# A change to a kernel

A Trainium2 kernel in raw Bass. Each change is traced through the code before it is run; then its result is given, and at the end why.

## The inputs

The reference program's inputs, by name, type and shape:

~~~text
L0_attn_hidden_states: float32 [4, 1024, 256]
L0_attn_Wqa: float32 [256, 192]
L0_attn_Wqb: float32 [192, 2048]
L0_attn_Wkva: float32 [256, 128]
L0_attn_Wkvb: float32 [64, 3072]
L0_attn_Wo: float32 [2048, 256]
L0_ffn_gate_w: float32 [16, 256]
L0_ffn_w_gate_up: float32 [16, 256, 352]
L0_ffn_w_down: float32 [16, 176, 256]
L0_ffn_shared_gate_up: float32 [256, 704]
L0_ffn_shared_down: float32 [352, 256]
~~~

## The kernel

This version passes the check below. Parts that the changes do not touch are left out, as marked.

~~~python
from collections import namedtuple
from contextlib import ExitStack
import numpy as np
import concourse.bass as bass
from concourse import mybir
ALU = mybir.AluOpType
ACT = mybir.ActivationFunctionType
AX_X = mybir.AxisListType.X
F32, F16, BF16 = mybir.dt.float32, mybir.dt.float16, mybir.dt.bfloat16
I32, U32 = mybir.dt.int32, mybir.dt.uint32
ds = bass.ds
P = 128
B, S, D = 4, 1024, 256
H, QL, NOPE, ROPE, VD = 16, 192, 64, 64, 128
C = 64
HD = NOPE + ROPE
TB = S // P
NT = B * TB
KD = D // P
NQ = H * HD
E, I_E, TOPK = 16, 176, 2
SI = 2 * I_E
# ... lines 23 to 42 left out
KS = 3
# ... lines 44 to 70 left out
def side_jobs():
    order = []
    for t in range(-2, NT + 2):
        jobs = [(name, tile) for name, tile in (("lat", t + 2), ("pe0", t + 2), ("pe1", t + 2), ("q0", t + 2), ("q1", t + 2),
                                                ("gate", t - 2), ("up", t - 2), ("out", t - 1), ("down", t - 2)) if has(tile)]
# ... lines 76 to 81 stand in the diff
    def __init__(self, eng, sem, per, first):
        self.eng, self.sem, self.per, self.first, self.n = eng, sem, per, first, 0
    def do(self, ins, after_wait=None):
        self.n += 1
        assert self.n <= self.per
        ins.then_inc(self.sem, 1)
        self.eng.wait_ge(self.sem, self.first(self.per, self.n))
        if after_wait is not None:
            after_wait(self.eng)
def build(nc, x, wqaT, wqb_peT, wqb_nopeT, wkva, wkT, wvT, wo, gateT, wgu, wd, wsg, wsd,
# ... lines 92 to 94 left out
    with ctx:
        def sb(name, shape, dt):
            return ctx.enter_context(nc.sbuf_tensor(name, shape, dt))
        def sem(name):
            return ctx.enter_context(nc.semaphore(name))
# ... lines 100 to 117 left out
        wq, wout, wsg_sb, wsd_sb = (weights[:, a:a + n].rearrange("p (s k n) -> p s k n", s=2, k=sh[1])
# ... lines 119 to 123 left out
        amax = sb("amax", [P, 8], F32)
# ... lines 125 to 132 left out
        amax_o = sb("amax_o", [P, 8], F32)
# ... lines 134 to 139 left out
        xT = sb("xT", [P, 3, 2, KD, P], F16)
        NPE = (H + 1) * ROPE
# ... lines 142 to 144 left out
        qs = work[:, 2 * NPE:2 * NPE + H * HD].bitcast(F16).rearrange("p (s h d) -> p s h d", s=2, h=H)
        ks_sb = sb("ks_sb", [P, KS, 2, HD], F16)
# ... lines 147 to 177 left out
        s_ps = ctx.enter_context(nc.psum_tensor("s_ps", [P, 4, 512], F32))
        t_ps = ctx.enter_context(nc.psum_tensor("t_ps", [P, 2, 512], F32))
        of_ps = ctx.enter_context(nc.psum_tensor("of_ps", [P, 2, 512], F32))
        o_ps, f_ps = of_ps[:, 0, :], of_ps[:, 1, :]
# ... lines 182 to 188 stand in the diff
                   o_evs o_ready hi_o lo_o oT_in ln2_done x2T_in gate_done hi_h lo_h hT_in
                   lg_done top_s ix_ready pick_s mask_ready slot_s slot_done dense_done
# ... lines 191 to 193 left out
        s = namedtuple("Signals", names)(*(sem(n) for n in names))
        w_gu = [sem(f"gate_up_in{k}") for k in range(KD)]
        xin = [sem(f"x_in{k}") for k in range(XS)]
        k_in = [sem(f"keys_in{k}") for k in range(KS)]
        x1_in = [sem(f"x1_in{k}") for k in range(2)]
        xn_s = [sem(f"xn_made{k}") for k in range(2)]
# ... lines 200 to 205 stand in the diff
        gb = wd_sb[:, :, :, :, :].rearrange("p k e s j -> p (k e s j)").bitcast(F32)
        def cut(view, at, *shape):
            n = int(np.prod(shape))
            v = view[:, at:at + n]
# ... lines 210 to 217 stand in the diff
        r_out, at = cut(gb, at, H // 2, D)
        r_wsg, at = cut(gb, at, KD, 2 * SI)
        r_wr, at = cut(gb, at, KD, E)
        r_wsd, _ = cut(oT[:, :, :, :].rearrange("p a k n -> p (a k n)").bitcast(F32), 0, 3, D)
        r_wq = work[:, 0:KD * (NQ + 2 * C)].rearrange("p (k n) -> p k n", k=KD)
        QLB = QL - P
# ... lines 224 to 236 stand in the diff
        d_raw = gb.rearrange("p (k e j) -> p k e j", k=2, e=E)
        gu_w, d_w = work[:, NPE:NPE + 2 * I_E], work[:, NPE + 2 * I_E:NPE + 2 * I_E + D]
        SPLIT_STEPS = 3 * KD
        E4 = 4
        PIECES = [(ga[:, n * E4 * 2 * I_E:(n + 1) * E4 * 2 * I_E], P) for n in range(KD * E // E4)]
# ... lines 242 to 267 left out
        CT = 2
        CB = 8
        NC = NT // CT
        c_in = [carve(q_mem if q < CB // 2 else work, (q % (CB // 2)) * TOPK * CT * D, (TOPK, CT, D), F32)[0] for q in range(CB)]
# ... lines 272 to 292 left out
        w_k = xn[:, 2 * NT:4 * NT].rearrange("p (t k) -> p t k", k=TOPK)
        early_pe = [qT[:, k, :, :].rearrange("p a n -> p (a n)").bitcast(F32)[:, 0:NPE].rearrange("p (h r) -> p h r", r=ROPE)
# ... lines 295 to 300 stand in the diff
        @block.sync
# ... lines 302 to 309 stand in the diff
            load(r_pe[0:QLB, 1, :], wqb_peT[P:QL, :], s.w_a)
            for k in range(XS):
                load(x_sb[:, k, :], x[k * P:(k + 1) * P, :], xin[k])
            load(r_wvT, wvT, s.w_o)
            load(r_wo, wo.rearrange("(h d) n -> d h n", d=VD), s.w_o)
# ... lines 315 to 317 left out
            def load_x(m):
                sp.wait_ge(s.ln1_done, 2 * (m - XS + 1))
                sp.dma_start(x_sb[:, m % XS, :], x[m * P:(m + 1) * P, :]).then_inc(xin[m % XS], 16)
# ... lines 321 to 324 left out
            def turn_x(m):
                sp.wait_ge(s.ln1_done, 2 * (m + 1))
                if has(m - 3):
                    sp.wait_ge(s.side_made, JOB["q1", m - 3] + 1)
                sp.dma_start_transpose(xT[:, m % 3].rearrange("p a k n -> p (a k) n"), xs[:, :]).then_inc(s.xT_in, 16)
            def turn_x2(p):
                sp.wait_ge(s.ln2_done, 2 * (p + 1))
                if has(p - 1):
                    sp.wait_ge(s.side_made, JOB["up", p - 1] + 1)
                sp.dma_start_transpose(x2T[:, :, :, :].rearrange("p a k n -> p (a k) n"),
# ... lines 335 to 341 stand in the diff
                                       qs.rearrange("p s h d -> p (s h d)")).then_inc(s.qT_in, 16)
            def turn_keys(n):
# ... lines 344 to 347 left out
                    sp.wait_ge(s.s_made, 2 * (unit_of(last, units(last) - 1) + 1))
# ... lines 349 to 354 stand in the diff
            def turn_hidden(q):
                sp.wait_ge(s.lo_h, q + 1)
                if has(q - 1):
                    sp.wait_ge(s.side_made, JOB["down", q - 1] + 1)
# ... lines 359 to 397 left out
            turn_x(0)
            load_x(2)
# ... lines 400 to 410 stand in the diff
                row = sp.value_load(tab[0:1, 0, ds(n, 1)], min_val=0, max_val=DUMMY)
                sp.dma_start(xg(q, 0, ROW), lists[ds(row, P), :]).then_inc(xg_in[q], 16)
            def early_rows(first, last):
                for n in range(first, last):
# ... lines 415 to 462 left out
            with sp.Fori(0, NC // CB) as m:
                for q in range(CB):
                    first = m * (CB * CT * P) + q * CT * P
# ... lines 466 to 478 left out
        def norm(eng, n, p):
            k0, k1 = (0 if has(n) else 1), (2 if has(p) else 1)
            w = [ln_w[:, a, k0:k1] for a in range(3)]
            var, y, u = w
            st_ = Steps(eng, s.ln_s, LN_STEPS, lambda per, k: per * n + k)
            eng.wait_ge(s.stats, n + 1)
            st_.do(eng.tensor_scalar(var, ln_mv[:, k0:k1, 1], EPS, None, ALU.add))
            st_.do(eng.tensor_scalar(y.bitcast(I32), var.bitcast(I32), -0.5, SEED, ALU.mult, ALU.add))
            for _ in range(NEWTON):
                st_.do(eng.tensor_tensor(u, y, var, ALU.mult))
                st_.do(eng.tensor_tensor(u, u, y, ALU.mult))
                st_.do(eng.tensor_scalar(u, u, -0.5, 1.5, ALU.mult, ALU.add))
                st_.do(eng.tensor_tensor(y, y, u, ALU.mult))
            parts = []
            if has(p):
                if has(p - 2):
                    eng.wait_ge(scattered[p % 2], 16 * TOPK * (p // 2))
                row = xs2[:, p % 2, 0]
                parts.append((1, x1[:, p % 2, :], row[:, 0:D], row[:, D:2 * D], p, s.ln2_done))
            if has(n):
                if n > 0:
                    eng.wait_ge(s.xT_in, 16 * n)
                parts.append((0, x_sb[:, n % XS, :], xs[:, 0:D], xs[:, D:2 * D], n, s.ln1_done))
            for k, src, hi, lo, tile, done in parts:
                eng.tensor_scalar(xn[:, :], src, ln_mv[:, k, 0:1], ln_w[:, 1, k:k + 1], ALU.subtract, ALU.mult).then_inc(xn_s[k], 1)
                eng.wait_ge(xn_s[k], tile + 1)
                eng.tensor_copy(hi, xn[:, :]).then_inc(done, 1)
                eng.wait_ge(done, 2 * tile + 1)
                eng.tensor_tensor(lo, xn[:, :], hi, ALU.subtract).then_inc(done, 1)
                eng.wait_ge(done, 2 * tile + 2)
            eng.sem_inc(s.normed, 1)
        def rope_cos(n):
            return cos_sb[:, n % TB, :].unsqueeze(1).broadcast_to([P, H + 1, ROPE])
        @block.tensor
# ... lines 513 to 523 stand in the diff
                for n, c in enumerate(WQ_ORDER):
                    src = r_qb if c < 2 else r_pe
                    cc = slice((c % 2) * 512, (c % 2) * 512 + 512)
                    if m:
                        pe_.wait_ge(s.wq_copied, n + 1)
                    elif n == 2:
                        pe_.wait_ge(s.qb_copied, 1)
# ... lines 531 to 544 stand in the diff
                for k in done:
                    for a, b in ((0, 0), (0, 1), (1, 0)):
                        last = mm(o, lhs(a, k), rhs(b, k), first, k == done[-1] and a == 1)
                        first = False
                return last
            def side_bank(name, tile):
# ... lines 551 to 559 stand in the diff
            def gates(q):
                side_bank("gate", q)
                pe_.wait_ge(s.x2T_in, 16 * (q + 1))
                if q == 0:
                    pe_.wait_ge(s.lo_made, len(SPLITS))
                split_product(f_ps[:, SI:SI + E], lambda a, k: x2T[:, a, k, :], lambda b, k: wr_sb[:, b, k, :], list(range(KD)))
                split_product(f_ps[:, 0:SI], lambda a, k: x2T[:, a, k, :], lambda b, k: wsg_sb[:, b, k, 0:SI],
                              list(range(KD))).then_inc(s.side_made, 1)
            def ups(q):
                side_bank("up", q)
                split_product(f_ps[:, 0:SI], lambda a, k: x2T[:, a, k, :], lambda b, k: wsg_sb[:, b, k, SI:2 * SI],
# ... lines 571 to 577 stand in the diff
                split_product(f_ps[:, 0:D], lambda a, k: oT[:, k // n, n * a + k % n, :], lambda b, k: wout[:, b, k, :],
                              list(range(H // 2))).then_inc(s.side_made, 1)
            def down(q):
                side_bank("down", q)
                pe_.wait_ge(s.mask_ready, q + 1)
                mm(f_ps[:, D:D + E], tri16[:, :], picked[:, :], True, True)
                mm(f_ps[:, D + E:D + 2 * E], ones16[:, :], picked[:, :], True, True)
# ... lines 585 to 587 left out
                split_product(f_ps[:, 0:D], lambda a, k: hT[0:rows(k), a, k, :],
                              lambda b, k: wsd_sb[0:rows(k), b, k, :], list(range(3))).then_inc(s.side_made, 1)
# ... lines 590 to 609 left out
            def scores(t, u, h):
# ... lines 611 to 615 left out
                for g, j0, j1 in halves(i)[h]:
                    base = 1024 * par + s_off(i, g)
                    c0, c1 = j0 * P, j1 * P
# ... lines 619 to 629 left out
            def first_scores(t):
                for u in range(2):
                    for h in range(2):
                        scores(t, u, h)
            def turn(t, u, h):
                i, g_ = t % TB, unit_of(t, u)
                L = (i + 1) * P
# ... lines 637 to 643 left out
            def values(t, u):
                i, g_ = t % TB, unit_of(t, u)
                G, U = GROUP[i], units(t)
# ... lines 647 to 669 left out
            def section(t):
# ... lines 671 to 674 left out
                for k in range(units(t)):
# ... lines 676 to 683 left out
                    side(t, k, 3)
                    if (t, k) == (NT - 1, 13):
# ... lines 686 to 705 stand in the diff
            pe_.wait_ge(s.tab_ready, 1)
# ... lines 707 to 798 left out
        def _(act):
            def copy(o, i):
                return act.copy(o, i)
            def load(dst, src, done):
                act.dma_start(dst, src).then_inc(done, 16)
# ... lines 804 to 812 left out
            act.wait_ge(s.qb_made, 1)
            copy(r_qb[:, 0, :], of_ps[:, :, :].rearrange("p a n -> p (a n)"))
            copy(r_qb[0:QLB, 1, :], t_ps[0:QLB, :, :].rearrange("p a n -> p (a n)")).then_inc(s.qb_copied, 1)
            for m in range(KD):
                for n, c in enumerate(WQ_ORDER):
                    act.wait_ge(s.wq_made, m * 4 + n + 1)
                    copy(r_wq[:, m, c * 512:(c + 1) * 512], s_ps[:, c, :]).then_inc(s.wq_copied, 1)
            def hi_parts(splits):
# ... lines 821 to 830 stand in the diff
                act.wait_ge(s.side_made, JOB["lat", n] + 1)
                if n > 1:
                    act.wait_ge(s.rope_done, n)
# ... lines 834 to 851 stand in the diff
                copy(qs[:, 0, :, NOPE:HD], pe_of(n)[:, 0:H, :]).then_inc(s.rot_s, 1)
            def gate_act(q):
                act.wait_ge(s.side_made, JOB["gate", q] + 1)
                act.activation(gate[:, :], f_ps[:, 0:SI], ACT.Tanh, scale=f_sgh).then_inc(s.gate_done, 1)
            def hidden_hi(q):
                act.wait_ge(s.side_free, JOB["up", q] + 1)
                if q > 0:
                    act.wait_ge(s.hT_in, 16 * q)
                copy(hs[:, 0, 0:SI], hid[:, :]).then_inc(s.hi_h, 1)
            def out_hi(p, hh):
                act.wait_ge(s.o_ready, 2 * p + hh + 1)
                if 2 * p + hh > 0:
                    act.wait_ge(s.oT_in, 16 * (2 * p + hh))
                copy(os_[:, 0, :], o_sb[:, :]).then_inc(s.hi_o, 1)
# ... lines 866 to 887 left out
            def exps(t, u, h):
                i, par, g_ = t % TB, u % 2, unit_of(t, u)
                G, L = GROUP[i], (i + 1) * P
                if h == 0:
                    act.wait_ge(s.max_ready, g_ + 1)
                if shifted(i, u):
                    half = probs[:, par, h * (G // 2) * L:(h + 1) * (G // 2) * L]
# ... lines 895 to 912 left out
            def prob_hi(t, u, h):
# ... lines 914 to 918 left out
                copy(pT[:, u % 2, 0, h, 0:w], t_ps[:, h, 0:w]).then_inc(s.hi_p, 1)
            def section(t):
                for k in range(units(t)):
# ... lines 922 to 927 left out
                    exps_ahead(t, k, 1)
# ... lines 929 to 954 stand in the diff
                act.wait_ge(s.m_xT, n + 1)
                copy(xgT[:, par, :, :, :].rearrange("p a k n -> p (a k n)"), tt[par][:, 0:4 * P]).then_inc(s.m_xTs, 1)
            def expert_gate(n, par):
# ... lines 958 to 960 left out
                copy(m_hs[:, par, 0, :], m_h[:, par, :]).then_inc(s.m_hi, 1)
# ... lines 962 to 982 left out
            for n in range(EARLY):
# ... lines 984 to 988 left out
                if n == 22:
                    for par in range(2):
                        act.wait_ge(stored[par], 16 * NT // 2)
                    act.wait_ge(s.side_made, JOB["down", NT - 1] + 1)
# ... lines 993 to 1003 left out
            with act.Fori(0, NC // CB) as m:
                for q in range(CB):
                    act.wait_ge(s.c_sum, m * CB + q + CB + 1)
                    first = m * (CB * CT * P) + q * CT * P
                    act.dma_start(out[ds(first, CT * P), :].rearrange("(c p) n -> p c n", p=P),
# ... lines 1009 to 1011 left out
        def _(dve):
            def link(ins):
                link.n += 1
# ... lines 1015 to 1020 stand in the diff
            dve.tensor_copy(maskbf[:, :], probs[:, 1, 0:P])
# ... lines 1022 to 1030 left out
            dve.sem_inc(s.c_ready, 1)
            dve.sem_inc(s.m_y, 1)
            dve.sem_inc(s.c_sum, CB)
            def largest(o, src):
                return dve.tensor_reduce(o, src, AX_X, ALU.max, apply_absolute_value=True)
            def scales(cols):
# ... lines 1037 to 1039 left out
            def lo_parts(first, last):
                for k in range(first, last):
                    raw, hi, lo, rows, col = SPLITS[k]
                    dve.wait_ge(s.hi_made, k + 1)
                    dve.scalar_tensor_tensor(lo[0:rows], raw[0:rows], winv[0:rows, col:col + 1], hi[0:rows],
                                             ALU.mult, ALU.subtract).then_inc(s.lo_made, 1)
            def first_weights():
                dve.wait_ge(s.w_b, 16 * 5)
# ... lines 1048 to 1051 left out
                for n in range(8):
                    dve.wait_ge(s.wq_copied, n + 1)
# ... lines 1054 to 1056 left out
                link(largest(amax[:, A_Q:A_Q + 1], amax_q[:, :]))
                dve.sem_inc(s.amax_ready, 1)
                dve.wait_ge(s.amax_reduced, 1)
                scales(slice(0, 2))
                link(dve.tensor_scalar(f_att, wamp[:, A_Q:A_Q + 1], wamp[:, A_KV:A_KV + 1], HD ** -0.5, ALU.mult, ALU.mult))
                dve.tensor_scalar(f_natt, f_att, -1.0, None, ALU.mult)
# ... lines 1063 to 1073 stand in the diff
                scales(slice(2, 6))
                dve.tensor_scalar(f_out, wamp[:, A_KV:A_KV + 1], wamp[:, A_O:A_O + 1], None, ALU.mult)
                dve.tensor_scalar(f_sgh, wamp[:, A_SG:A_SG + 1], 0.5, None, ALU.mult)
                link(dve.tensor_scalar(f_sd, wamp[:, A_SG:A_SG + 1], wamp[:, A_SG:A_SG + 1], 0.5 / HSCALE, ALU.mult, ALU.mult))
                link(dve.tensor_scalar(f_sd, f_sd, wamp[:, A_SD:A_SD + 1], None, ALU.mult))
                dve.sem_inc(s.scales, 1)
            def expert_magnitudes(first, last):
                half = KD * E // E4
# ... lines 1082 to 1086 left out
                for n in range(first, last):
                    src, rows = PIECES[n]
                    ins = largest(amax_e[0:rows, n:n + 1], src)
                if last == len(PIECES):
# ... lines 1091 to 1093 left out
                    dve.sem_inc(s.gu_amax, 1)
            def expert_scales():
                dve.wait_ge(s.gu_red, 1)
                scales(slice(6, 8))
                dve.tensor_scalar(f_guh, wamp[:, A_GU:A_GU + 1], 0.5, None, ALU.mult)
                link(dve.tensor_scalar(f_ed, wamp[:, A_GU:A_GU + 1], wamp[:, A_GU:A_GU + 1], 0.5 / HSCALE, ALU.mult, ALU.mult))
                link(dve.tensor_scalar(f_ed, f_ed, wamp[:, A_D:A_D + 1], None, ALU.mult))
# ... lines 1101 to 1116 stand in the diff
                dve.tensor_tensor(pe_n, pe_n, rope_cos(n), ALU.mult).then_inc(s.rot_s, 1)
                dve.wait_ge(s.rot_s, 3 * n + 1)
                dve.tensor_tensor(pe_n, pe_n, rot2, ALU.add).then_inc(s.rot_s, 1)
            def rope_lo(n):
                dve.wait_ge(s.rot_s, 3 * n + 3)
                dve.tensor_tensor(ks_sb[:, n % KS, 1, C:HD], pe_of(n)[:, H, :], ks_sb[:, n % KS, 0, C:HD], ALU.subtract)
                dve.tensor_tensor(qs[:, 1, :, NOPE:HD], pe_of(n)[:, 0:H, :], qs[:, 0, :, NOPE:HD], ALU.subtract).then_inc(s.rope_done, 1)
            def out_norm(p, hh):
                U = units(p)
                dve.wait_ge(s.pv_made, unit_of(p, (hh + 1) * (U // 2) - 1) + 1)
                half = 2 * p + hh
                if shifted(p % TB, hh):
                    dve.wait_ge(s.sum_done, p // TB + 1)
                dve.reciprocal(rsum[:, :], ssum[:, p % 2, hh * (H // 2):(hh + 1) * (H // 2)]).then_inc(s.o_evs, 1)
                dve.wait_ge(s.o_evs, half + 1)
                if half > 0:
                    dve.wait_ge(s.lo_o, half)
                dve.tensor_tensor(o_sb[:, :].rearrange("p (h c) -> p h c", c=C), o_ps.rearrange("p (h c) -> p h c", c=C),
                                  rsum[:, :].unsqueeze(2).broadcast_to([P, H // 2, C]), ALU.mult).then_inc(s.o_ready, 1)
            def out_lo(p, hh):
                dve.wait_ge(s.hi_o, 2 * p + hh + 1)
                dve.tensor_tensor(os_[:, 1, :], o_sb[:, :], os_[:, 0, :], ALU.subtract).then_inc(s.lo_o, 1)
# ... lines 1139 to 1143 left out
            def means(n, p):
                if n > 0:
                    dve.wait_ge(s.normed, n)
                if has(n):
                    dve.wait_ge(xin[n % XS], 16 * (n // XS + 1))
                    last = dve.bn_stats(ln_st[:, 0, 0:6], x_sb[:, n % XS, :])
                if has(p):
                    dve.wait_ge(s.side_free, JOB["out", p] + 1)
                    last = dve.bn_stats(ln_st[:, 1, 0:6], x1[:, p % 2, :])
                last.then_inc(s.stat_s, 1)
                dve.wait_ge(s.stat_s, n + 1)
                if has(n):
                    last = dve.bn_aggr(ln_mv[:, 0, :], ln_st[:, 0, 0:6])
                if has(p):
                    last = dve.bn_aggr(ln_mv[:, 1, :], ln_st[:, 1, 0:6])
                last.then_inc(s.stats, 1)
# ... lines 1160 to 1229 left out
            def maxima(t, u):
                i, par, g_ = t % TB, u % 2, unit_of(t, u)
                G, L = GROUP[i], (i + 1) * P
                w = s_off(i, 1) if G > 1 else L
                view = s_flat[:, 1024 * par:1024 * par + G * w].rearrange("p (g n) -> p g n", g=G)[:, :, 0:L]
                dve.wait_ge(s.s_made, 2 * g_ + 2)
                dve.tensor_reduce(smax[:, par, 0:G], view, AX_X, ALU.max).then_inc(s.maxs, 1)
                dve.wait_ge(s.maxs, g_ + 1)
                if shifted(i, u):
                    dve.tensor_tensor(probs[:, par, 0:G * L].rearrange("p (g n) -> p g n", g=G), view,
                                      smax[:, par, 0:G].unsqueeze(2).broadcast_to([P, G, L]),
                                      ALU.subtract).then_inc(s.max_ready, 1)
                    return
                dve.tensor_scalar(nmax[:, par, 0:G], smax[:, par, 0:G], f_natt, None, ALU.mult).then_inc(s.max_ready, 1)
            def half_maxima(t, u):
                i, par, g_ = t % TB, u % 2, unit_of(t, u)
                G = GROUP[i]
                for h in range(2):
                    dve.wait_ge(s.s_made, 2 * g_ + h + 1)
                    bank = s_ps[:, 2 * par + h, :]
# ... lines 1250 to 1258 left out
                if G == 1:
                    last = dve.scalar_tensor_tensor(nmax[:, par, 0:1], smax[:, par, 0:1], smax[:, par, 1:2], f_natt, ALU.max,
# ... lines 1261 to 1274 left out
            def prob_lo(t, u, h):
                w = P * len(half_tiles(t % TB, h))
                dve.wait_ge(s.hi_p, 2 * unit_of(t, u) + h + 1)
                dve.tensor_tensor(pT[:, u % 2, 1, h, 0:w], t_ps[:, h, 0:w], pT[:, u % 2, 0, h, 0:w],
                                  ALU.subtract).then_inc(s.lo_p, 1)
            def shifted_sums(t, u):
                i = t % TB
                G, L = GROUP[i], (i + 1) * P
                dve.tensor_reduce(ssum[:, t % 2, 0:G], probs[:, u % 2, 0:G * L].rearrange("p (g n) -> p g n", g=G),
                                  AX_X, ALU.add).then_inc(s.sum_done, 1)
            means(0, -1)
            means(1, -1)
            means(2, -1)
# ... lines 1288 to 1309 stand in the diff
            def search(t, at_):
                if t in SEARCH and at_ in SEARCH[t]:
                    expert_magnitudes(*SEARCH[t][at_])
# ... lines 1313 to 1347 left out
            def later_table():
# ... lines 1349 to 1352 left out
                dve.sem_inc(s.tab_made, 1)
            def store_table(k, first, last):
                dve.wait_ge(s.tab_turned, k)
                link(dve.tensor_copy(tab[:, :, first:last], f_ps[0:1, 0:2 * P].rearrange("p (a n) -> p a n", a=2)[:, :, 0:last - first]))
                dve.sem_inc(s.tab_ready, 1)
            def section(t):
                for k in range(units(t)):
# ... lines 1360 to 1364 left out
                    if shifted(t % TB, k):
                        shifted_sums(t, k)
# ... lines 1367 to 1372 stand in the diff
                        early_blocks()
# ... lines 1374 to 1376 left out
                        early_slots()
# ... lines 1378 to 1383 stand in the diff
            def expert_hidden(n, par):
# ... lines 1385 to 1390 left out
                dve.tensor_tensor(m_hs[:, par, 1, :], m_h[:, par, :], m_hs[:, par, 0, :], ALU.subtract).then_inc(s.m_lo, 1)
# ... lines 1392 to 1443 left out
            with dve.Fori(0, NC // CB) as m:
                for q in range(CB):
                    dve.wait_ge(c_loaded[q], m * 32 + 32)
                    for k in range(TOPK):
                        for c in range(CT):
                            tile = m * (CB * CT) + (q * CT + c)
                            row = dense_sb[:, ds(tile, 1), :].rearrange("p a n -> p (a n)")
                            last = dve.scalar_tensor_tensor(row, c_in[q][:, k, c, :], w_k[:, ds(tile, 1), k], row, ALU.mult, ALU.add)
# ... lines 1452 to 1456 left out
        def _(pool):
            def split_expert(e):
                def step(n, ins):
                    ins.then_inc(s.split, 1)
# ... lines 1461 to 1466 left out
                for k in range(KD):
# ... lines 1468 to 1474 left out
                    pool.tensor_tensor(gu[:, 1, :], gu_w, gu[:, 0, :], ALU.subtract)
# ... lines 1476 to 1482 stand in the diff
                    sin_b = sin_sb[:, n % TB, k:ROPE:2].unsqueeze(1).broadcast_to([P, H + 1, ROPE // 2])
                    st_.do(pool.tensor_tensor(rot2[:, :, k:ROPE:2], pe_of(n)[:, :, 1 - k:ROPE:2], sin_b, ALU.mult))
                if shares_rope(n):
                    pool.sem_inc(s.rope_s, 4)
                    return
                pool.sem_inc(s.rot_s, 3)
                st_.do(pool.tensor_tensor(pe, pe, rope_cos(n), ALU.mult))
                st_.do(pool.tensor_tensor(pe, pe, rot2, ALU.add))
                pool.wait_ge(s.qT_in, 16 * n)
                st_.do(pool.tensor_copy(ks_sb[:, n % KS, 0, C:HD], pe[:, H, :]))
                st_.do(pool.tensor_copy(qs[:, 0, :, NOPE:HD], pe[:, 0:H, :]))
                pool.tensor_tensor(ks_sb[:, n % KS, 1, C:HD], pe[:, H, :], ks_sb[:, n % KS, 0, C:HD], ALU.subtract)
                pool.tensor_tensor(qs[:, 1, :, NOPE:HD], pe[:, 0:H, :], qs[:, 0, :, NOPE:HD], ALU.subtract).then_inc(s.rope_done, 1)
            def out_lo(p, hh):
                pool.wait_ge(s.hi_o, 2 * p + hh + 1)
                pool.tensor_tensor(os_[:, 1, :], o_sb[:, :], os_[:, 0, :], ALU.subtract).then_inc(s.lo_o, 1)
            def hidden_lo(q):
                pool.wait_ge(s.hi_h, q + 1)
                pool.tensor_tensor(hs[:, 1, 0:SI], hid[:, :], hs[:, 0, 0:SI], ALU.subtract).then_inc(s.lo_h, 1)
# ... lines 1502 to 1530 left out
            def section(t):
# ... lines 1532 to 1558 left out
                if t == 3:
                    pool.wait_ge(s.gu_amax, 1)
# ... lines 1561 to 1570 stand in the diff
                pool.wait_ge(s.m_y, n + 2)
                own_wait(pool)
# ... lines 1573 to 1637 left out
~~~

## The check

Each version is built for the chip and then run in the instruction-level simulator with its race detector on. The run must end, and the outputs must be finite and agree with the reference within bounds. A version can fail by a data race, a semaphore race, a deadlock, NaN or inf, wrong values, a read of memory that it has not written, or a refusal by the build. The simulator fills memory that was never written with NaN and refuses most reads of bytes that still belong to an earlier tile.

## Change 1, to the kernel above

~~~diff
--- before.py
+++ after.py
@@ -76,6 +76,9 @@
         order += sorted(jobs, key=lambda job: places_in(t)[job[0]]) if has(t) else jobs
     return {job: k for k, job in enumerate(order)}
 JOB = side_jobs()
+FIRST_JOBS = ["lat", "pe0", "pe1", "q0", "q1"]
+def first_use(name, n):
+    return divmod(5 * n + FIRST_JOBS.index(name), 4)
 SEED = 1597463007.0
 A_Q, A_KV, A_O, A_SG, A_SD, A_R, A_GU, A_D = range(8)
 class Steps:
@@ -182,7 +185,7 @@
         tt = [t_ps[:, g, :].bitcast(F16) for g in range(2)]
         ot = of_ps[:, 0, :].bitcast(F16)
         s_flat = s_ps[:, :, :].rearrange("p a n -> p (a n)")
-        names = """c_in w_k w_a w_o w_b c_ready qb_made qb_copied wq_made wq_copied wo_made wo_copied prep
+        names = """c_in w_k zeros w_a w_o w_b c_ready qb_made qb_copied wq_made wq_copied wo_made wo_copied prep
                    amax_ready amax_reduced scales hi_made lo_made w_d
                    stat_s stats ln_s normed row_s ln1_done xT_in side_made side_free hi_q rope_s rot_s rope_done qT_in ckv_ready
                    s_made maxs max_ready exp_done p_made hi_p lo_p pv_made sum_done
@@ -200,6 +203,7 @@
         scattered = [sem(f"scattered{k}") for k in range(2)]
         stored = [sem(f"stored{k}") for k in range(2)]
         xg_in = [sem(f"xg_in{k}") for k in range(XG)]
+        first_free = [sem(f"first_free{k}") for k in range(4)]
         m_out = [sem(f"m_out{k}") for k in range(8)]
         c_loaded = [sem(f"c_loaded{k}") for k in range(8)]
         ga = wgu_sb[:, :, :, :, :].rearrange("p k e s j -> p (k e s j)").bitcast(F32)
@@ -210,8 +214,8 @@
             return (v.rearrange("p (a b) -> p a b", a=shape[0]) if len(shape) == 2 else v), at + n
         r_wqaT, at = cut(ga, 0, 2, D)
         r_pe, at = cut(ga, at, 2, H * ROPE)
-        r_nopeT, at = cut(ga, at, H, QL)
-        r_wkT, at = cut(ga, at, H, C)
+        r_nopeT, at = cut(ga, at, H // 2, QL)
+        r_wkT, at = cut(ga, at, H // 2, 2 * C)
         r_qb, at = cut(ga, at, 2, H * C)
         r_wvT, at = cut(ga, at, H, C)
         r_wo, at = cut(gb, 0, H, D)
@@ -224,13 +228,14 @@
         WQ_ORDER = (2, 3, 0, 1)
         SPLITS = [
             (r_wq[:, :, NQ:], wq[:, 0, :, NQ:], wq[:, 1, :, NQ:], P, A_KV),
-            *((r_wq[:, :, a:a + NQ // 2], wq[:, 0, :, a:a + NQ // 2], wq[:, 1, :, a:a + NQ // 2], P, A_Q) for a in (NQ // 2, 0)),
+            *((r_wq[:, :, a:a + 512], wq[:, 0, :, a:a + 512], wq[:, 1, :, a:a + 512], P, A_Q)
+              for a in (H * NOPE, H * NOPE + 512, 0, 512)),
+            (r_wsd, wsd_sb[:, 0], wsd_sb[:, 1], P, A_SD),
             (r_out, wout[:, 0], wout[:, 1], P, A_O),
             (r_wsg, wsg_sb[:, 0], wsg_sb[:, 1], P, A_SG),
-            (r_wsd, wsd_sb[:, 0], wsd_sb[:, 1], P, A_SD),
             (r_wr, wr_sb[:, 0], wr_sb[:, 1], P, A_R),
         ]
-        FIRST = 3
+        FIRST = 5
         wgu_v = wgu.rearrange("e (k p) j -> p k e j", k=KD)
         wd_v = wd.rearrange("e (k p) n -> p k e n", p=KE)
         gu_raw = ga.rearrange("p (k e j) -> p k e j", k=KD, e=E)
@@ -295,6 +300,14 @@
                     for k in range(2)]
         def pe_of(n):
             return early_pe[n] if n < 2 else pe
+        early_banks = [f_ps, o_ps, t_ps[:, 0, :], t_ps[:, 1, :]]
+        def bank_of(name, n):
+            return early_banks[first_use(name, n)[1]] if n < 2 else f_ps
+        def released(name, n):
+            if n < 2:
+                use, k = first_use(name, n)
+                return first_free[k], use + 1
+            return s.side_free, JOB[name, n] + 1
         def own_wait(eng):
             eng.sem_inc(s.passed, 1)
         block = ctx.enter_context(nc.Block())
@@ -302,8 +315,10 @@
         def _(sp):
             def load(dst, src, done):
                 sp.dma_start(dst, src).then_inc(done, 16)
-            load(r_nopeT[0:NOPE], wqb_nopeT, s.w_k)
-            load(r_wkT[0:NOPE], wkT, s.w_k)
+            for e in range(2):
+                half = slice(e * NOPE, (e + 1) * NOPE)
+                load(r_nopeT[half], wqb_nopeT.rearrange("d (a b) l -> b d a l", b=2)[e], s.w_k)
+                load(r_wkT[half, :, e * C:(e + 1) * C], wkT.rearrange("d (a b) c -> b d a c", b=2)[e], s.w_k)
             load(r_wqaT[:, 0, :], wqaT[0:P, :], s.w_a)
             load(r_wqaT[0:QLB, 1, :], wqaT[P:QL, :], s.w_a)
             load(r_pe[:, 0, :], wqb_peT[0:P, :], s.w_a)
@@ -335,7 +350,8 @@
                                        xs2[:, p % 2, 0, 0:2 * D]).then_inc(s.x2T_in, 16)
             def turn_queries(n):
                 sp.wait_ge(s.rope_done, n + 1)
-                sp.wait_ge(s.side_free, JOB["q1", n] + 1)
+                for name in ("q0", "q1"):
+                    sp.wait_ge(*released(name, n))
                 if has(n - 2):
                     sp.wait_ge(s.s_made, 2 * (unit_of(n - 2, units(n - 2) - 1) + 1))
                 sp.dma_start_transpose(qT[:, n % 2].rearrange("p s (h n) -> p (s h) n", n=P),
@@ -349,6 +365,8 @@
                 sp.dma_start_transpose(kT[:, :, i * P:(i + 1) * P], ks_sb[:, n % KS].rearrange("p s d -> p (s d)")).then_inc(k_in[n % KS], 16)
             def turn_output(p, hh):
                 sp.wait_ge(s.lo_o, 2 * p + hh + 1)
+                if p == 0 and hh == 0:
+                    sp.wait_ge(s.lo_made, FIRST + 1)
                 if has(p - 1):
                     sp.wait_ge(s.side_made, JOB["out", p - 1] + 1)
                 sp.dma_start_transpose(oT[:, hh], os_[:, :, :].rearrange("p a n -> p (a n)")).then_inc(s.oT_in, 16)
@@ -400,11 +418,11 @@
             turn_x(1)
             load_x(3)
             turn_x(2)
+            load_x(4)
+            turn_x(3)
             for n in range(2):
                 turn_keys(n)
                 turn_queries(n)
-            load_x(4)
-            turn_x(3)
             for t in range(NT):
                 section(t)
             def expert_rows(n, q):
@@ -513,11 +531,12 @@
         def _(pe_):
             def mm(o, a, b, start, stop):
                 return pe_.matmul(o, a, b, start=start, stop=stop)
-            pe_.wait_ge(s.w_k, 16 * 2)
-            for h in range(H):
-                mm(of_ps[:, h // 8, (h % 8) * C:(h % 8 + 1) * C], r_nopeT[0:NOPE, h, 0:P], r_wkT[0:NOPE, h, :], True, True)
-                last = mm(t_ps[0:QLB, h // 8, (h % 8) * C:(h % 8 + 1) * C], r_nopeT[0:NOPE, h, P:QL],
-                          r_wkT[0:NOPE, h, :], True, True)
+            pe_.wait_ge(s.w_k, 16 * 4)
+            pe_.wait_ge(s.zeros, 1)
+            for h in range(H // 2):
+                bank, at_ = h // 4, (h % 4) * 2 * C
+                mm(of_ps[:, bank, at_:at_ + 2 * C], r_nopeT[:, h, 0:P], r_wkT[:, h, :], True, True)
+                last = mm(t_ps[0:QLB, bank, at_:at_ + 2 * C], r_nopeT[:, h, P:QL], r_wkT[:, h, :], True, True)
             last.then_inc(s.qb_made, 1)
             pe_.wait_ge(s.w_a, 16 * 4)
             for m in range(KD):
@@ -531,14 +550,15 @@
                     mm(s_ps[:, c, :], r_wqaT[:, 0, m * P:(m + 1) * P], src[:, 0, cc], True, False)
                     mm(s_ps[:, c, :], r_wqaT[0:QLB, 1, m * P:(m + 1) * P], src[0:QLB, 1, cc], False,
                        True).then_inc(s.wq_made, 1)
-            pe_.wait_ge(s.w_o, 16 * 2)
-            for hp in range(H // 2):
-                bank = (of_ps if hp % 4 < 2 else t_ps)[:, hp % 2, 0:D]
-                if hp >= 4:
-                    pe_.wait_ge(s.wo_copied, hp - 3)
-                for e in range(2):
-                    last = mm(bank[e * C:(e + 1) * C], r_wvT[:, 2 * hp + e, :], r_wo[:, 2 * hp + e, :], True, True)
-                last.then_inc(s.wo_made, 1)
+            def fold_out(first, last):
+                pe_.wait_ge(s.w_o, 16 * 2)
+                for pair in range(first, last):
+                    if pair >= 2:
+                        pe_.wait_ge(s.wo_copied, pair - 1)
+                    for h in range(4 * pair, 4 * pair + 4):
+                        made = mm(t_ps[h % 2 * C:(h % 2 + 1) * C, pair % 2, h % 4 // 2 * D:][:, 0:D], r_wvT[:, h, :], r_wo[:, h, :],
+                                  True, True)
+                    made.then_inc(s.wo_made, 1)
             def split_product(o, lhs, rhs, done):
                 n = len(done)
                 first = True
@@ -551,9 +571,14 @@
                 if JOB[name, tile] > 0:
                     pe_.wait_ge(s.side_free, JOB[name, tile])
             def project(n, name, c0, w):
-                side_bank(name, n)
+                if n < 2:
+                    use, k = first_use(name, n)
+                    if use > 0:
+                        pe_.wait_ge(first_free[k], use)
+                else:
+                    side_bank(name, n)
                 pe_.wait_ge(s.xT_in, 16 * (n + 1))
-                split_product(f_ps[:, 0:w], lambda a, k: xT[:, n % 3, a, k, :], lambda b, k: wq[:, b, k, c0:c0 + w],
+                split_product(bank_of(name, n)[:, 0:w], lambda a, k: xT[:, n % 3, a, k, :], lambda b, k: wq[:, b, k, c0:c0 + w],
                               list(range(KD))).then_inc(s.side_made, 1)
             def latent(n):
                 project(n, "lat", NQ, 2 * C)
@@ -571,7 +596,7 @@
                               list(range(KD))).then_inc(s.side_made, 1)
             def out_projection(p):
                 if p == 0:
-                    pe_.wait_ge(s.lo_made, FIRST + 1)
+                    pe_.wait_ge(s.lo_made, FIRST + 2)
                 side_bank("out", p)
                 pe_.wait_ge(s.oT_in, 32 * (p + 1))
                 n = H // 4
@@ -686,20 +711,21 @@
                         turn_table(1, ("down", NT - 3))
                 side(t, units(t), 0)
             pe_.wait_ge(s.c_ready, 1)
-            pe_.wait_ge(s.lo_made, 1)
-            pe_.wait_ge(s.wo_copied, H // 2)
+            columns = {"pe0": H * NOPE, "pe1": H * NOPE + 512, "q0": 0, "q1": 512}
             for n in range(2):
+                if n == 0:
+                    pe_.wait_ge(s.lo_made, 1)
                 latent(n)
-                if n == 0:
-                    pe_.wait_ge(s.lo_made, 2)
-                project(n, "pe0", H * NOPE, 512)
-                project(n, "pe1", H * NOPE + 512, 512)
-                if n == 0:
-                    pe_.wait_ge(s.lo_made, FIRST)
-                project(n, "q0", 0, 512)
-                if n == 1:
-                    first_scores(0)
-                project(n, "q1", 512, 512)
+                for k, name in enumerate(FIRST_JOBS[1:]):
+                    if n == 0:
+                        pe_.wait_ge(s.lo_made, k + 2)
+                    project(n, name, columns[name], 512)
+            for k in (2, 3):
+                pe_.wait_ge(first_free[k], 2)
+            fold_out(0, 2)
+            first_scores(0)
+            fold_out(2, H // 4)
+            pe_.wait_ge(s.wo_copied, H // 4)
             for t in range(NT):
                 section(t)
             values(NT - 1, units(NT - 1) - 1)
@@ -821,10 +847,9 @@
                 for raw, hi, lo, rows, col in splits:
                     act.activation(hi[0:rows], raw[0:rows], ACT.Copy, scale=winv[0:rows, col:col + 1]).then_inc(s.hi_made, 1)
             def out_weights(first, last):
-                for hp in range(first, last):
-                    act.wait_ge(s.wo_made, hp + 1)
-                    copy(r_out[:, hp, :], (of_ps if hp % 4 < 2 else t_ps)[:, hp % 2, 0:D]).then_inc(s.wo_copied, 1)
-            out_weights(0, 4)
+                for pair in range(first, last):
+                    act.wait_ge(s.wo_made, pair + 1)
+                    copy(r_out[:, 2 * pair:2 * pair + 2, :].rearrange("p a n -> p (a n)"), t_ps[:, pair % 2, :]).then_inc(s.wo_copied, 1)
             act.wait_ge(s.scales, 1)
             hi_parts(SPLITS[:FIRST])
             def latent_copies(n):
@@ -834,18 +859,20 @@
                 if n >= KS:
                     act.wait_ge(k_in[n % KS], 16 * (n // KS))
                     act.wait_ge(s.ckv_ready, n - KS + 1)
-                copy(pe_of(n)[:, H, :], f_ps[:, C:2 * C])
-                copy(ks_sb[:, n % KS, 0, 0:C], f_ps[:, 0:C]).then_inc(s.hi_q, 1)
+                bank = bank_of("lat", n)
+                copy(pe_of(n)[:, H, :], bank[:, C:2 * C])
+                copy(ks_sb[:, n % KS, 0, 0:C], bank[:, 0:C]).then_inc(s.hi_q, 1)
             def rope_copy(n, g):
                 act.wait_ge(s.side_made, JOB[f"pe{g}", n] + 1)
                 if n > 1 and g == 0:
                     act.wait_ge(s.rope_done, n)
-                copy(pe_of(n)[:, 8 * g:8 * g + 8, :], f_ps.rearrange("p (h r) -> p h r", r=ROPE)).then_inc(s.side_free, 1)
+                copy(pe_of(n)[:, 8 * g:8 * g + 8, :],
+                     bank_of(f"pe{g}", n).rearrange("p (h r) -> p h r", r=ROPE)).then_inc(released(f"pe{g}", n)[0], 1)
             def query_hi(n, g):
                 act.wait_ge(s.side_made, JOB[f"q{g}", n] + 1)
                 if n > 0 and g == 0:
                     act.wait_ge(s.qT_in, 16 * n)
-                copy(qs[:, 0, 8 * g:8 * g + 8, 0:NOPE], f_ps.rearrange("p (h r) -> p h r", r=NOPE)).then_inc(s.hi_q, 1)
+                copy(qs[:, 0, 8 * g:8 * g + 8, 0:NOPE], bank_of(f"q{g}", n).rearrange("p (h r) -> p h r", r=NOPE)).then_inc(s.hi_q, 1)
             def rope_hi(n):
                 act.wait_ge(s.rot_s, 3 * n + 2)
                 copy(ks_sb[:, n % KS, 0, C:HD], pe_of(n)[:, H, :])
@@ -929,26 +956,33 @@
                     side(t, k, 3)
                     if (t, k) == (0, 0):
                         load(gu_raw[:, 1], wgu_v[:, 1], w_gu[1])
+                    if (t, k) == (1, 1):
+                        hi_parts(SPLITS[FIRST + 2:])
                 side(t, units(t), 0)
                 if t == 0:
+                    act.wait_ge(s.scales, 2)
+                    hi_parts(SPLITS[FIRST:FIRST + 2])
+                if t == 1:
                     act.wait_ge(s.lo_made, len(SPLITS))
                     for k in range(2):
                         load(d_raw[0:KE, k], wd_v[:, k], s.w_d)
-            out_weights(4, H // 2)
+            latent_copies(0)
             load(gu_raw[:, 0], wgu_v[:, 0], w_gu[0])
-            for n in range(2):
-                latent_copies(n)
-                rope_copy(n, 0)
-                rope_copy(n, 1)
-                query_hi(n, 0)
-                if n == 0:
-                    query_hi(n, 1)
-                rope_hi(n)
+            rope_copy(0, 0)
+            rope_copy(0, 1)
+            query_hi(0, 0)
+            query_hi(0, 1)
+            latent_copies(1)
+            rope_hi(0)
+            rope_copy(1, 0)
+            rope_copy(1, 1)
+            out_weights(0, 2)
+            query_hi(1, 0)
+            query_hi(1, 1)
+            rope_hi(1)
             exps(0, 0, 0)
             exps(0, 0, 1)
-            query_hi(1, 1)
-            act.wait_ge(s.scales, 2)
-            hi_parts(SPLITS[FIRST:])
+            out_weights(2, H // 4)
             for t in range(NT):
                 section(t)
             def xg_copy(n, par):
@@ -1015,6 +1049,9 @@
                 ins.then_inc(s.prep, 1)
                 dve.wait_ge(s.prep, link.n)
             link.n = 0
+            for e in range(2):
+                ins = dve.memset(r_wkT[e * NOPE:(e + 1) * NOPE, :, (1 - e) * C:(2 - e) * C], 0.0)
+            ins.then_inc(s.zeros, 1)
             dve.wait_ge(s.c_in, 16 * 9)
             dve.tensor_copy(id16[:, :], id32[:, :])
             dve.tensor_copy(idbf[:, :], id32[:, :])
@@ -1063,11 +1100,11 @@
                 dve.sem_inc(s.scales, 1)
                 lo_parts(0, FIRST)
             def out_magnitudes():
-                for n in range(8):
+                for n in range(H // 4):
                     dve.wait_ge(s.wo_copied, n + 1)
-                    last = largest(amax_o[:, n:n + 1], r_out[:, n, :])
+                    last = largest(amax_o[:, n:n + 1], r_out[:, 2 * n:2 * n + 2, :].rearrange("p a n -> p (a n)"))
                 link(last)
-                link(largest(amax[:, A_O:A_O + 1], amax_o[:, :]))
+                link(largest(amax[:, A_O:A_O + 1], amax_o[:, 0:H // 4]))
                 dve.sem_inc(s.amax_ready, 1)
             def other_scales():
                 dve.wait_ge(s.amax_reduced, 2)
@@ -1101,16 +1138,17 @@
                 dve.sem_inc(s.gu_scale, 1)
             def latent_lo(n):
                 dve.wait_ge(s.hi_q, 3 * n + 1)
-                dve.tensor_tensor(ks_sb[:, n % KS, 1, 0:C], f_ps[:, 0:C], ks_sb[:, n % KS, 0, 0:C], ALU.subtract).then_inc(s.side_free, 1)
+                dve.tensor_tensor(ks_sb[:, n % KS, 1, 0:C], bank_of("lat", n)[:, 0:C], ks_sb[:, n % KS, 0, 0:C],
+                                  ALU.subtract).then_inc(released("lat", n)[0], 1)
             def latent_copy(n):
-                dve.wait_ge(s.side_free, JOB["lat", n] + 1)
+                dve.wait_ge(*released("lat", n))
                 dve.scalar_tensor_tensor(ckv[:, :, n % TB, :], ks_sb[:, n % KS, :, 0:C], 1.0, ks_sb[:, n % KS, :, 0:C], ALU.mult,
                                          ALU.max).then_inc(s.ckv_ready, 1)
             def query_lo(n, g):
                 dve.wait_ge(s.hi_q, 3 * n + 2 + g)
                 hs_ = slice(8 * g, 8 * g + 8)
-                dve.tensor_tensor(qs[:, 1, hs_, 0:NOPE], f_ps.rearrange("p (h r) -> p h r", r=NOPE), qs[:, 0, hs_, 0:NOPE],
-                                  ALU.subtract).then_inc(s.side_free, 1)
+                dve.tensor_tensor(qs[:, 1, hs_, 0:NOPE], bank_of(f"q{g}", n).rearrange("p (h r) -> p h r", r=NOPE),
+                                  qs[:, 0, hs_, 0:NOPE], ALU.subtract).then_inc(released(f"q{g}", n)[0], 1)
             def rope_sum(n):
                 dve.wait_ge(s.rope_s, 6 * n + 6)
                 pe_n = pe_of(n)
@@ -1288,22 +1326,23 @@
             first_weights()
             latent_lo(0)
             latent_copy(0)
+            means(3, -1)
             query_lo(0, 0)
             rope_sum(0)
             query_lo(0, 1)
-            rope_lo(0)
             latent_lo(1)
             latent_copy(1)
+            rope_lo(0)
+            rope_sum(1)
+            query_lo(1, 0)
+            query_lo(1, 1)
+            for k in range(4):
+                dve.wait_ge(first_free[k], 3 if k < 2 else 2)
+            dve.sem_inc(s.side_free, 2 * len(FIRST_JOBS))
+            maxima(0, 0)
+            rope_lo(1)
+            maxima(0, 1)
             out_magnitudes()
-            rope_sum(1)
-            other_scales()
-            means(3, -1)
-            query_lo(1, 0)
-            rope_lo(1)
-            maxima(0, 0)
-            query_lo(1, 1)
-            maxima(0, 1)
-            lo_parts(FIRST, len(SPLITS))
             SEARCH = {0: {0: (0, 2), 'end': (2, 4)}, 1: {2: (4, 5), 3: (5, 6), 'end': (6, 8)},
                       2: {1: (8, 9), 3: (9, 10), 5: (10, 11), 7: (11, 12)},
                       3: {1: (12, 13), 3: (13, 14), 5: (14, 15), 7: (15, 16)}}
@@ -1367,6 +1406,10 @@
                     side(t, k, 2)
                     side(t, k, 3)
                     search(t, k)
+                    if (t, k) == (0, 0):
+                        other_scales()
+                    if (t, k) == (1, 1):
+                        lo_parts(FIRST + 2, len(SPLITS))
                     if (t, k) == (4, 2):
                         expert_scales()
                     if (t, k) == (NT - 1, 10):
@@ -1378,6 +1421,8 @@
                     if (t, k) == (NT - 1, 14):
                         store_table(1, 0, EARLY)
                 side(t, units(t), 0)
+                if t == 0:
+                    lo_parts(FIRST, FIRST + 2)
                 search(t, "end")
             for t in range(NT):
                 section(t)
@@ -1476,7 +1521,11 @@
                     step(3 * k + 3, pool.tensor_tensor(d[0:KE, 1, :], d_w[0:KE], d[0:KE, 0, :], ALU.subtract))
             def rope(n):
                 st_ = Steps(pool, s.rope_s, 6, lambda per, k: per * n + k)
-                pool.wait_ge(s.side_free, max(JOB["pe1", n], JOB["lat", n]) + 1)
+                if n < 2:
+                    for name in ("lat", "pe0", "pe1"):
+                        pool.wait_ge(*released(name, n))
+                else:
+                    pool.wait_ge(s.side_free, max(JOB["pe1", n], JOB["lat", n]) + 1)
                 if n == 1:
                     pool.wait_ge(s.rot_s, 2)
                 for k in range(2):
@@ -1561,10 +1610,12 @@
                     pool.partition_all_reduce(amax_all[:, 6:8], amax[:, 6:8], P, bass.bass_isa.ReduceOp.max).then_inc(s.gu_red, 1)
                 if i is not None and i >= TB // 2:
                     split_expert((TB // 2) * (t // TB) + i - TB // 2)
+            norm(pool, 3, -1)
             rope(0)
+            rope(1)
             pool.wait_ge(s.amax_ready, 2)
             pool.partition_all_reduce(amax_all[:, 2:6], amax[:, 2:6], P, bass.bass_isa.ReduceOp.max).then_inc(s.amax_reduced, 1)
-            for t in range(-1, NT):
+            for t in range(NT):
                 section(t)
             def send(n, q):
                 k = q % XB
~~~

### Trace

1. The hunks in order.
 - `first_use` maps the ten first jobs onto four banks.
 - New semaphores are `zeros` and `first_free[0..3]`.
 - `r_nopeT` and `r_wkT` become 8-deep, head-paired views, so later offsets in `ga` move.
 - SPLITS grows to 9 entries, wsd moves ahead of out, and FIRST becomes 5.
 - `bank_of` and `released` are added.
 - SP: four `w_k` loads, `turn_queries` waits for both halves, a new wait in `turn_output`, and `load_x(4)`/`turn_x(3)` move earlier.
 - PE: paired fold of the key weights, `fold_out`, projections over four banks.
 - ACT: new start order; late `hi_parts` go into sections 0 and 1.
 - DVE: the memsets, a new start order, `sem_inc(s.side_free, 10)`, late `lo_parts`.
 - Pool: `norm(pool, 3, -1)`, both ropes, and no section(-1).

2. Bank table from `divmod(5 * n + index, 4)`.
 - n=0: lat (use 0, bank 0), pe0 (0,1), pe1 (0,2), q0 (0,3), q1 (1,0).
 - n=1: lat (1,1), pe0 (1,2), pe1 (1,3), q0 (2,0), q1 (2,1).
 - Final counts are 3, 3, 2, 2, which matches `3 if k < 2 else 2`.
 - Could a `first_free` wait be met by the wrong increment? ACT and DVE both increment, but PE waits `first_free[k], use` before each reuse, so the increments of one semaphore are serial. Value use+1 has one meaning.

3. The key fold. The tensor engine computes lhsT.T @ rhs over 128 rows. Rows 0–63 hold even heads and rows 64–127 odd heads. `r_wkT` is block diagonal: the loads fill columns e*C, and the memsets fill (1-e)*C on the same rows. The bytes are disjoint and all written. PE waits `w_k` 64 and `zeros`; the second memset carries the increment behind the first on VectorE's FIFO queue. Pair h lands in bank h//4 at (h%4)*128, where heads 2h and 2h+1 stood before.

4. `ga` offsets in words: wqaT 0–511, pe 512–2559, nopeT 2560–4095, wkT 4096–5119, r_qb 5120–7167, wvT 7168–8191. Half 0 of `gu_raw` is 0–5631, so its load now covers the start of r_qb. Is r_qb still being read then? ACT waited for every `wq_made` before `latent_copies(0)`, and the load comes after it, so those products are over. Half 1 covers wvT; its load at (0,0) follows `out_weights(2, H // 4)`, which waits `wo_made` 4.

5. `qs` overlaps `r_wq`: qs occupies work words 2176–4223, which is r_wq k=1, columns 0–2047. PE now starts q0 of tile 0 with only `lo_made` 4 met, so split 4 (columns 512–1023) may still be read by DVE. Does `query_hi(0, 0)` overwrite it? Heads 0–7 of the hi plane are words 0–511, columns 0–511, which are split 3. Heads 8–15 are split 4, and q1 waits `lo_made` 5. The finer order fits exactly. Pool's rotation comes after `latent_lo(0)`, which follows all of `first_weights`; DVE's own lo plane waits for `hi_q` 2 and 3, which ACT raises only behind PE's `lo_made` 4 and 5 waits.

6. Start-up waits, followed for a cycle.
 - PE q1(0) needs `latent_lo(0)`; lat(1) needs `rope_copy(0,0)`; pe0(1) needs `rope_copy(0,1)`; pe1(1) needs `query_lo(0,0)`; q0(1) needs `query_lo(0,1)`; q1(1) needs `latent_lo(1)`. All precede, on their engines, anything needing the result.
 - Pool `norm(3)` needs DVE `means(3)`, issued before `rope_sum(0)`, and `xT_in` 48 from `turn_x(2)`.
 - SP `turn_x(3)` needs `ln1_done` 8 and `side_made` 5, both reached without any keys or queries.
 - `rope_hi(0)` needs `rope_sum(0)`; `rope_lo(0)` then lets `turn_queries(0)` run, releasing `query_hi(1, 0)`, which waits `qT_in` 16.
 - ACT's `out_weights(0, 2)` stands before that, but `fold_out(0, 2)` needs only the two rope copies already issued on ACT.
 No cycle appears.

7. Rotation counts: `rot_s` reaches 2 by `rope_sum(0)` and 3 by `rope_hi(0)`. DVE waits for 3 in `rope_lo(0)` before `rope_sum(1)` makes 4 and 5. Pool's `rot_s` 2 protects rot2 before rope(1). For tile 2, `latent_copies` waits `rope_done` 2.

8. The side-bank handover: DVE waits for all four banks, then adds 10. JOB numbers 0–9 are exactly tiles 0 and 1, so the first job of tile 2 waits 10. The last f_ps reader, `query_lo(1,0)`, is behind that. Values into o_ps depend on `maxima(0, 0)` and its successors, issued after the bank-1 wait.

9. `fold_out`: heads 4p..4p+3 go to partitions (h%2)*64 and columns (h%4)//2*256 of t_ps bank p%2. The copy into `r_out[:, 2 * pair:2 * pair + 2]` keeps the old head order. Each product is a single start/stop, so clearing bits in a shared bank loses nothing, since the Trainium skill's PSUM page says the start flag clears bits and not data. Pairs 2 and 3 wait `wo_copied` 1 and 2; sections wait 4. The maximum uses `amax_o[:, 0:4]`, all written.

10. Late splits: split 5 is wsd, whose raw data sits in `oT`. Who protects it from the first output transpose? `sp.wait_ge(s.lo_made, FIRST + 1)`, value 6. Out projection 0 waits 7, the first gate 9. ACT reads r_out after `scales` 2, which DVE reached through `wo_copied`, so its own copies are complete.

11. Could that SP wait stall section 0? lo 5 and 6 come at the end of section 0 on DVE, after ACT's hi parts. `out_hi(0, 1)` waits `oT_in` 16; placed in ACT's section 0, it would close a cycle. Its input needs the last unit's values of tile 0; the tail call `values(NT - 1, units(NT - 1) - 1)` suggests that unit is evaluated one section later. The side placement is left out. On the printed lines no cycle closes.

12. `d_raw` now loads after section 1, behind `lo_made` 9, so r_out, r_wsg and r_wr in `gb` are dead. Its first pieces, (8, 9), are searched in section 2. DVE's lo 7–8 at (1,1) pairs with ACT's hi at (1,1).

13. Removing Pool's section(-1) removes unprinted work. `norm(3)` and `rope(1)` are explicitly restored, matching `means(3, -1)` and `rope_sum(1)`.

14. Weighing: no certain fault was found. The riskiest new access is qs over r_wq, closed by `pe_.wait_ge(s.lo_made, k + 2)`. The remaining risk is a stall around `turn_output` through left-out placements. A pass is expected.

Verdict before the run: it passes the check (chance of passing: 77 in 100).

### Result

The version passed the check. It also gave the right result on a Trainium2 chip.

## Why change 1 passed

A near version failed with a data race:

~~~text
PsumBankConflict: PSUM bank conflict (core 0): Activation READ(t_ps) and the earlier PE WRITE(t_ps) both use PSUM bank 4, partitions 0-31, and nothing orders them: the earlier instruction is PE instruction #95 and engine Activation is only synchronized with PE instructions through #94.
Prior Instruction I-2651 :  PE Matmult out=[dt.float32@t_ps_set+256:[[1024, 64], [1, 256]]] in=[dt.float32@wd_sb_set+512:[[8192, 128], [1, 256]], dt.float32@wgu_sb_set+7296:[[11264, 128], [1, 64]]] start_tensor_calc=True stop_tensor_calc=True tile_size=(128, 64) tile_position=(0, 0) 
[cut]
~~~

From that version to this one (the hunks that bear on the fault; 7 others are left out):

~~~diff
--- before.py
+++ after.py
@@ -551,10 +553,10 @@
             def fold_out(first, last):
                 pe_.wait_ge(s.w_o, 16 * 2)
-                for hp in range(first, last):
-                    bank = t_ps[:, hp % 4 // 2, hp % 2 * D:][:, 0:D]
-                    if hp >= 4:
-                        pe_.wait_ge(s.wo_copied, hp - 3)
-                    for e in range(2):
-                        made = mm(bank[e * C:(e + 1) * C], r_wvT[:, 2 * hp + e, :], r_wo[:, 2 * hp + e, :], True, True)
+                for pair in range(first, last):
+                    if pair >= 2:
+                        pe_.wait_ge(s.wo_copied, pair - 1)
+                    for h in range(4 * pair, 4 * pair + 4):
+                        made = mm(t_ps[h % 2 * C:(h % 2 + 1) * C, pair % 2, h % 4 // 2 * D:][:, 0:D], r_wvT[:, h, :], r_wo[:, h, :],
+                                  True, True)
                     made.then_inc(s.wo_made, 1)
             def split_product(o, lhs, rhs, done):
@@ -721,8 +723,8 @@
             for k in (2, 3):
                 pe_.wait_ge(first_free[k], 2)
-            fold_out(0, 4)
+            fold_out(0, 2)
             first_scores(0)
-            fold_out(4, H // 2)
-            pe_.wait_ge(s.wo_copied, H // 2)
+            fold_out(2, H // 4)
+            pe_.wait_ge(s.wo_copied, H // 4)
             for t in range(NT):
                 section(t)
@@ -846,7 +848,7 @@
                     act.activation(hi[0:rows], raw[0:rows], ACT.Copy, scale=winv[0:rows, col:col + 1]).then_inc(s.hi_made, 1)
             def out_weights(first, last):
-                for hp in range(first, last):
-                    act.wait_ge(s.wo_made, hp + 1)
-                    copy(r_out[:, hp, :], t_ps[:, hp % 4 // 2, hp % 2 * D:][:, 0:D]).then_inc(s.wo_copied, 1)
+                for pair in range(first, last):
+                    act.wait_ge(s.wo_made, pair + 1)
+                    copy(r_out[:, 2 * pair:2 * pair + 2, :].rearrange("p a n -> p (a n)"), t_ps[:, pair % 2, :]).then_inc(s.wo_copied, 1)
             act.wait_ge(s.scales, 1)
             hi_parts(SPLITS[:FIRST])
@@ -975,5 +977,5 @@
             rope_copy(1, 0)
             rope_copy(1, 1)
-            out_weights(0, 4)
+            out_weights(0, 2)
             query_hi(1, 0)
             query_hi(1, 1)
@@ -981,5 +983,5 @@
             exps(0, 0, 0)
             exps(0, 0, 1)
-            out_weights(4, H // 2)
+            out_weights(2, H // 4)
             for t in range(NT):
                 section(t)
~~~

The place where the near version broke was the output fold through `t_ps`. Its two banks each hold two 256-column products of a head pair, so a copy released after half a bank could read while PE still writes the other half.

The near version did this. Its `fold_out` put `hp` 0 and 1 in bank `hp % 4 // 2` = 0 and raised `wo_made` after each. ACT's first copy waited for 1 only, with `hp` 1 still to come. The message fits: the write at `t_ps_set+256` covers 64 partitions, its operands at +512 and +7296 are head 2 of `r_wo` and `r_wvT` (7168 + 128), and Activation is ordered only through PE #94 while the write is #95. The columns are disjoint, but the bank and quadrant are shared. The message calls that unordered use a conflict, and the Trainium skill's PSUM page says to guard by bank × quadrant, not by address.

This version runs `for h in range(4 * pair, 4 * pair + 4)` and only then `made.then_inc(s.wo_made, 1)`: one signal per full bank. ACT's copy takes the whole bank, `t_ps[:, pair % 2, :]`. In the other direction, `pe_.wait_ge(s.wo_copied, pair - 1)` holds pairs 2 and 3 until pairs 0 and 1 are copied.

The trace in hindsight. The closest step is 9: it traced the banks, columns and `wo_copied` reuse, but did not ask whether ACT could read a bank half written, and did not state that `wo_made` now counts full banks.

Step 6 is false in "`fold_out(0, 2)` needs only the two rope copies". PE is in order, so the fold also stands behind `q0` and `q1` of tile 1, which need `query_lo(0, 1)` and `latent_lo(1)`, and it waits for `w_o` 32. Those too are free of `out_weights(0, 2)`, so no cycle follows.

Step 11 rested on the left-out place of `out_hi` and the last values of tile 0, and step 13 on unprinted section(-1) work; the simulator pass settles that no stall or race arose there in that run.

To carry over. When two products are packed into one PSUM bank and copied out by another engine, check that the producer's signal comes after the last write to that bank, and that the next write there waits for the copy; disjoint columns do not separate them.
